# A change to a kernel

A Trainium2 kernel in raw Bass. Each change is traced through the code before it is run; then its result is given, and at the end why.

## The inputs

From the reference program:

~~~python
kernel_name = 'mk_adj_resnorm_d4_adj_r2_85d72c'
~~~

The reference program's inputs, by name, type and shape:

~~~text
x: float32 [8, 1024, 128]
adj: float32 [1024, 1024]
L0_gnn_g_w: float32 [257]
L0_gnn_g_b: float32 []
L0_gnn_weight: float32 [128, 128]
L0_gnn_bias: float32 [128]
L1_gnn_w: float32 [128, 128]
L1_gnn_a_src: float32 [128]
L1_gnn_a_dst: float32 [128]
L2_gnn_Theta1: float32 [640, 128]
L2_gnn_bias: float32 [128]
L3_gnn_weight_1: float32 [128, 128, 7]
~~~

## The kernel

This version passes the check below. Parts that the changes do not touch are left out, as marked.

~~~python
from contextlib import ExitStack
import concourse.bass as bass
from concourse import mybir
ALU = mybir.AluOpType
ACT = mybir.ActivationFunctionType
F32 = mybir.dt.float32
F32R = mybir.dt.float32r
BF16 = mybir.dt.bfloat16
P = 128
S = 2
EPS = 1e-5
SLOPE = 0.2
FAR = -1e30
def gnn_kernel(
# ... lines 15 to 20 left out
    b_rel: bass.AP,
# ... lines 22 to 24 left out
    theta: bass.AP,
# ... lines 26 to 28 left out
):
    B, N, D = x.shape
    NB = N // P
    PAIRS = B // S
    K_CHEB = theta.shape[0] // D
    K_CONV = w_conv.shape[2]
    assert D == P and w_att.shape == (D, D) and K_CHEB == 5 and K_CONV == 7 and NB == 8
    x_v = x.rearrange("(q s) (ib p) d -> q s p ib d", s=S, p=P)
    out_v = out.rearrange("(q s) (ib p) d -> q s p ib d", s=S, p=P)
    adj_v = adj.rearrange("(nb p) w -> nb p w", p=P)
    adj_c = adj.rearrange("(nb p) (wb c) -> wb p nb c", p=P, c=P)
    early = nc.dram_tensor("after_relation", (B, N, D), F32, kind="Internal").ap()
    early_v = early.rearrange("(q s) (ib p) d -> q s p ib d", s=S, p=P)
    mid = nc.dram_tensor("after_attention", (B, N, D), F32, kind="Internal").ap()
    mid_v = mid.rearrange("(q s) (ib p) d -> q s p ib d", s=S, p=P)
    dst_row = nc.dram_tensor("dst_row", (S, N), F32, kind="Internal").ap()
    shift_row = nc.dram_tensor("shift_row", (S, 2, N), F32, kind="Internal").ap()
    def wait(eng, sem, value):
        if not isinstance(value, int) or value > 0:
            eng.wait_ge(sem, value)
    ctx = ExitStack()
    with ctx:
        def sb(name, shape, dt=F32, c=ctx):
            return c.enter_context(nc.sbuf_tensor(name, shape, dt))
        def psum(name, shape, c=ctx):
            return c.enter_context(nc.psum_tensor(name, shape, F32))
        def sem(name, c=ctx):
            return c.enter_context(nc.semaphore(name))
        at_hi = sb("at_hi", [P, NB, N], F32R)
        at_lo = sb("at_lo", [P, NB, N], F32R)
        ident = sb("ident", [P, P])
        eps_t = sb("eps_t", [P, S * NB])
        half_t = sb("half_t", [P, S * NB])
# ... lines 62 to 69 stand in the diff
            w1 = sb("w1", [P, D + 2], F32, c12)
# ... lines 71 to 77 stand in the diff
                att_w_t = sb("att_w_t", [P, D], F32, c)
                a_sd = sb("a_sd", [P, 2], F32, c)
                tp = psum("tp", [P, 4, 512], c)
                tw = psum("tw", [P, 512], c)
                td = psum("td", [P, 512], c)
                adj_in = [sem(f"adj_in{n}", c) for n in range(NB)]
                w_in = sem("w_in", c)
                g_in = sem("g_in", c)
                att_in = sem("att_in", c)
                zeroed = sem("zeroed", c)
                made = sem("made", c)
                t_ready = sem("t_ready", c)
                hi_done = sem("hi_done", c)
                lo_done = sem("lo_done", c)
                wt_ready = sem("wt_ready", c)
                wt_done = sem("wt_done", c)
                wsd_ready = sem("wsd_ready", c)
                block = c.enter_context(nc.Block())
                @block.sync
                def _(sp):
                    for n in range(NB):
                        sp.dma_start(a_in[:, n, :], adj_v[n]).then_inc(adj_in[n], 16)
                    for s in range(S):
                        sp.dma_start(xin[:, :, s, :], x_v[0, s]).then_inc(x_in[s], 16)
                    sp.dma_start(w0[:, 0:D], w_rel).then_inc(w_in, 16)
                    col = g_w.rearrange("(n a) -> n a", a=1)
                    sp.dma_start(w0[:, D:D + 1], col[D:2 * D, :]).then_inc(w_in, 16)
# ... lines 105 to 121 stand in the diff
                @block.tensor
                def _(pe):
                    pe.wait_ge(made, 1)
                    pe.wait_ge(att_in, 64)
                    nc.tensor.transpose(tw[:, 0:P], w1[:, 0:D], ident[:]).then_inc(wt_ready, 1)
                    for h in range(2):
                        for jb in range(NB):
                            u = h * NB + jb
                            if u >= 4:
                                pe.wait_ge(lo_done, u - 3)
                            for k in range(4):
                                ib = h * 4 + k
                                if jb == 0:
                                    pe.wait_ge(adj_in[ib], 16)
                                last = nc.tensor.transpose(tp[:, u % 4, k * P:(k + 1) * P],
                                                           a_in[:, ib, jb * P:(jb + 1) * P], ident[:])
                            last.then_inc(t_ready, 1)
                    pe.wait_ge(wt_done, 1)
                    nc.tensor.matmul(td[:, 0:2], att_w_t[:], a_sd[:], start=True, stop=True).then_inc(wsd_ready, 1)
                @block.scalar
                def _(act):
                    act.dma_start(w1[:, 0:D], w_att).then_inc(att_in, 16)
# ... lines 144 to 147 left out
                    nc.scalar.activation(att_w_t[:], tw[:, 0:P], ACT.Copy).then_inc(wt_done, 1)
                    for u in range(2 * NB):
                        h, jb = u // NB, u % NB
                        act.wait_ge(t_ready, u + 1)
                        nc.scalar.activation(at_hi[:, jb, h * 512:(h + 1) * 512], tp[:, u % 4, :],
                                             ACT.Copy).then_inc(hi_done, 1)
                    act.wait_ge(wsd_ready, 1)
                    nc.scalar.activation(w1[:, D:D + 2], td[:, 0:2], ACT.Copy)
                @block.vector
                def _(dve):
                    def mask(n):
                        dve.wait_ge(adj_in[n], 16)
                        nc.vector.tensor_scalar(mask_n[:, n, :], a_in[:, n, :], 0.0, FAR, ALU.is_le, ALU.mult)
                    for n in range(NB // 2):
                        mask(n)
                    for u in range(2 * NB):
# ... lines 164 to 168 left out
                        nc.vector.tensor_tensor(at_lo[:, jb, half], tp[:, u % 4, :],
                                                at_hi[:, jb, half].bitcast(F32), ALU.subtract).then_inc(lo_done, 1)
            with ExitStack() as c:
# ... lines 172 to 181 left out
                row = sb("row", [P, S, D], F32, c)
# ... lines 183 to 198 left out
                e_sd = sb("e_sd", [P, S, NB, 2], F32, c)
                e_d2 = sb("e_d2", [P, S, NB], F32, c)
                e_d8 = sb("e_d8", [P, S, NB], F32, c)
# ... lines 202 to 210 left out
                RING = 5
# ... lines 212 to 216 left out
                U_T, U_V, U_S, U_Y, U_H = 0, 4, 10, 11, 19
# ... lines 218 to 229 left out
                stored = [sem(f"stored{s}", c) for s in range(S)]
                x1_in = [sem(f"x1_in{s}", c) for s in range(S)]
                dst_out = sem("dst_out", c)
                dst_in = sem("dst_in", c)
# ... lines 234 to 250 left out
                def _(sp):
                    def dst_to_row(p, s):
                        sp.wait_ge(freed["a"], p * REL["a"] + order[U_H + 5 * s + 4])
                        sp.dma_start(dst_row[s].rearrange("(ib p) -> p ib", p=P), e_sd[:, s, :, 1],
                                     allow_slow_non_contiguous=True).then_inc(dst_out, 16)
                    def spread_dst(p, s):
                        sp.wait_ge(dst_out, p * (16 * S) + (16 * s + 16))
                        sp.dma_start(dst_bc[:], dst_row[s].partition_broadcast(P)).then_inc(dst_in, 16)
# ... lines 259 to 263 left out
                    def spread_shift(p, s):
                        sp.wait_ge(shift_out, p * (32 * S) + (32 * s + 32))
                        for k in range(2):
                            sp.dma_start(shift_bc[:, s, k, :],
                                         shift_row[s, k].partition_broadcast(P)).then_inc(shift_in[s], 16)
                    def store(p, s):
                        sp.wait_ge(x2_ready[s], p + 1)
                        sp.dma_start(mid_v[p, s], x1[:, s, :, :]).then_inc(stored[s], 16)
# ... lines 272 to 276 left out
                    def residual(p, s):
                        wait(sp, stored[s], p * 16)
# ... lines 279 to 283 left out
                    def steady(p, more):
# ... lines 285 to 290 left out
                        spread_dst(p + 1, 0)
                        store(p, 0)
                        residual(p + 1, 0)
                        dst_to_row(p + 1, 1)
                        shift_to_row(p + 1, 0)
                        spread_dst(p + 1, 1)
                        spread_shift(p + 1, 0)
                        store(p, 1)
                        residual(p + 1, 1)
                    reload(1)
                    save(0)
                    for s in range(S):
                        residual(0, s)
                    dst_to_row(0, 0)
                    spread_dst(0, 0)
                    dst_to_row(0, 1)
                    shift_to_row(0, 0)
                    spread_dst(0, 1)
                    spread_shift(0, 0)
                    with sp.Fori(0, PAIRS - 2) as p:
                        steady(p, True)
# ... lines 312 to 317 stand in the diff
                        store(PAIRS - 1, s)
                    for s in range(S):
                        sp.wait_ge(stored[s], 16 * PAIRS)
                @block.tensor
                def _(pe):
                    def bank(p, u):
                        before = u - RING
                        if before < 0:
                            before = before + SLOTS
                            p = p - 1
                        if before == UNITS:
                            before -= RING
                        if not (isinstance(p, int) and p < 0):
                            wait(pe, freed[kinds[before]], p * REL[kinds[before]] + order[before])
                        return u % RING
                    def transposes(p, u, s, src):
                        for half in range(2):
                            if src is x0:
                                pe.wait_ge(x1_ready[s], p * 2 + (half + 1))
                            b = bank(p, u + half)
                            for k in range(4):
                                last = nc.tensor.transpose(ring[:, b, k * P:(k + 1) * P],
                                                           src[:, half * 4 + k, s, :], ident[:])
                            last.then_inc(unit_ready, 1)
                    def project(p, u, u_t, s, w):
                        wait(pe, freed["a"], p * REL["a"] + order[u_t + 1])
                        for g, (b0, n) in enumerate(GROUPS):
                            b = bank(p, u + g)
                            for k in range(n):
                                last = nc.tensor.matmul(v_view(b, n)[:, k, :], x_t[:, s, (b0 + k) * P:(b0 + k + 1) * P],
# ... lines 348 to 385 left out
                    def attend(p, s, b0, b1):
                        if b0 == 0:
                            pe.wait_ge(att_free, p * S + (s + 1))
                        for jb in range(b0, b1):
# ... lines 390 to 405 left out
                    with pe.Fori(0, PAIRS - 1) as p:
# ... lines 407 to 418 left out
                    for s in range(S):
                        attend(PAIRS - 1, s, 0, NB)
                @block.scalar
                def _(act):
                    def copy_t(p, u, s, total=False):
                        for half in range(2):
                            act.wait_ge(unit_ready, p * UNITS + (u + half + 1))
                            nc.scalar.activation(x_t[:, s, half * 512:(half + 1) * 512], ring[:, (u + half) % RING, :],
                                                 ACT.Copy,
                                                 accum_out=x_sum[:, s, half:half + 1] if total else None
                                                 ).then_inc(freed["a"], 1)
                    def relation(p):
                        for s in range(S):
                            copy_t(p, U_T + 2 * s, s, total=True)
                        for s in range(S):
                            for g, (b0, n) in enumerate(GROUPS):
                                u = U_V + 3 * s + g
                                act.wait_ge(unit_ready, p * UNITS + (u + 1))
                                src = v_view(u % RING, n)[:, :, 0:D]
                                nc.scalar.activation(v_f[:, b0:b0 + n, s, :], src, ACT.Copy)
                                nc.scalar.activation(v_hi[:, b0:b0 + n, s, :], src, ACT.Copy,
                                                     scale=w_r[:, 0:1]).then_inc(v_hi_done, 1)
                    def heads(p, s):
                        u = U_H + 5 * s
                        for g, (b0, n) in enumerate(GROUPS):
                            act.wait_ge(unit_ready, p * UNITS + (u + 2 + g + 1))
                            src = v_view((u + 2 + g) % RING, n)
                            nc.scalar.activation(h_ext[:, s, b0:b0 + n, 0:D], src[:, :, 0:D], ACT.Copy)
                            nc.scalar.activation(e_sd[:, s, b0:b0 + n, :], src[:, :, D:D + 2],
                                                 ACT.Copy).then_inc(freed["a"], 1)
# ... lines 449 to 461 left out
                    def expo(p, s, b0, b1):
                        for jb in range(b0, b1):
                            act.wait_ge(masked, p * (S * NB) + (s * NB + jb + 1))
                            nc.scalar.activation(pt[:, jb % TILES, :], pt[:, jb % TILES, :], ACT.Exp,
                                                 bias=e_d2[:, s, jb:jb + 1]).then_inc(exp_done, 1)
                    def steady(p, more):
                        expo(p, 0, 0, NB)
                        norm0(p + 1, 0)
                        copy_t(p + 1, U_H, 0)
                        expo(p, 1, 0, 1)
                        heads(p + 1, 0)
                        expo(p, 1, 1, 2)
                        norm0(p + 1, 1)
                        expo(p, 1, 2, 4)
                        norm1(p, 0)
                        copy_t(p + 1, U_H + 5, 1)
                        expo(p, 1, 4, NB)
                        heads(p + 1, 1)
                        if more:
                            relation(p + 2)
                        norm1(p, 1)
# ... lines 483 to 489 stand in the diff
                    with act.Fori(0, PAIRS - 2) as p:
                        steady(p, True)
                    steady(PAIRS - 2, False)
                    expo(PAIRS - 1, 0, 0, NB)
                    expo(PAIRS - 1, 1, 0, 4)
                    norm1(PAIRS - 1, 0)
                    expo(PAIRS - 1, 1, 4, NB)
                    norm1(PAIRS - 1, 1)
                @block.vector
                def _(dve):
                    count = [0]
                    def link(ins):
                        count[0] += 1
                        ins.then_inc(step, 1)
                        dve.wait_ge(step, count[0])
                    def restart():
                        dve.sem_clear(step)
                        count[0] = 0
                    def project(p):
                        for s in range(S):
                            for g, (b0, n) in enumerate(GROUPS):
                                u = U_V + 3 * s + g
                                src = v_view(u % RING, n)
                                dve.wait_ge(v_hi_done, p * (2 * 3) + (s * 3 + g + 1))
                                nc.vector.scalar_tensor_tensor(
                                    out=v_lo[:, b0:b0 + n, s, :], in0=src[:, :, 0:D], scalar=w_r[:, 0:1],
                                    in1=v_hi[:, b0:b0 + n, s, :].bitcast(F32), op0=ALU.mult, op1=ALU.subtract)
                                nc.vector.tensor_copy(s_j[:, b0:b0 + n, s, :], src[:, :, D + 1:D + 2]).then_inc(freed["d"], 1)
                    def sums(p):
                        dve.wait_ge(unit_ready, p * UNITS + (U_S + 1))
                        src = ring[:, U_S % RING, :].rearrange("p (k s d) -> p k s d", k=2, s=S)
# ... lines 521 to 527 stand in the diff
                    def row_sum(p, ib):
                        u = U_Y + ib
                        if ib == 0:
                            wait(dve, saved, p * (16 * S))
                        dve.wait_ge(unit_ready, p * UNITS + (u + 1))
                        nc.vector.tensor_tensor(x0[:, ib, :, :], ring[:, u % RING, 0:S * D].rearrange("p (s d) -> p s d", s=S),
                                                row[:], ALU.add).then_inc(freed["d"], 1)
                    def row_stats(p, ib):
                        dve.wait_ge(freed["d"], p * REL["d"] + order[U_Y + ib])
                        for s in range(S):
# ... lines 538 to 550 stand in the diff
                                                            in1=z_t[:, s, :], op0=ALU.mult, op1=ALU.max))
                        nc.vector.tensor_tensor(shift[:, s, 0, :], src, m_t[:, s, :], ALU.subtract)
                        nc.vector.scalar_tensor_tensor(out=shift[:, s, 1, :], in0=src, scalar=SLOPE, in1=m_t[:, s, :],
                                                       op0=ALU.mult, op1=ALU.subtract).then_inc(shift_ready, 1)
                    def leaky(p, s, jb):
                        if jb == 0:
                            dve.wait_ge(shift_in[s], p * 32 + 32)
                        dve.wait_ge(tile_free, p * (S * NB) + (s * NB + jb + 1))
                        nc.vector.scalar_tensor_tensor(out=pt[:, jb % TILES, :], in0=shift_bc[:, s, 0, :],
                                                       scalar=e_d8[:, s, jb:jb + 1], in1=shift_bc[:, s, 1, :],
                                                       op0=ALU.add, op1=ALU.max).then_inc(leaky_done, 1)
                    def mask(p, s, jb):
                        tile = pt[:, jb % TILES, :]
                        dve.wait_ge(leaky_done, p * (S * NB) + (s * NB + jb + 1))
                        nc.vector.tensor_tensor(tile, tile, mask_t[:, jb, :], ALU.add).then_inc(masked, 1)
                    def scores(p, s, b0, b1):
                        for jb in range(b0, b1 + 1):
                            if jb < b1:
                                leaky(p, s, jb)
                            if jb > b0:
                                mask(p, s, jb - 1)
                    def finish(p, s):
                        dve.wait_ge(tile_free, p * (S * NB) + (s * NB + NB + TILES))
                        dve.wait_ge(x1_in[s], p * 16 + 16)
                        for g, (b0, n) in enumerate(GROUPS):
                            src = att[:, g, 0:n * (D + 1)].rearrange("p (k c) -> p k c", c=D + 1)
                            last = nc.vector.reciprocal(r_den[:, b0:b0 + n], src[:, :, D])
                        link(last)
                        for g, (b0, n) in enumerate(GROUPS):
                            for k in range(n):
                                last = nc.vector.scalar_tensor_tensor(
                                    out=x1[:, s, b0 + k, :], in0=att[:, g, k * (D + 1):k * (D + 1) + D],
                                    scalar=r_den[:, b0 + k:b0 + k + 1], in1=x1[:, s, b0 + k, :], op0=ALU.mult, op1=ALU.add)
                        last.then_inc(att_free, 1)
                        dve.wait_ge(att_free, p * S + (s + 2))
                        for ib in range(NB):
                            last = nc.vector.bn_stats(stats1[:, ib, :], x1[:, s, ib, :])
                        last.then_inc(stats1_ready, 1)
                    project(0)
                    sums(0)
                    for ib in range(NB):
                        row_sum(0, ib)
                        row_stats(0, ib)
# ... lines 594 to 601 stand in the diff
                        sums(p + 1)
                        maximum(p, 1)
                        for n in range(NB // 2):
                            leaky(p, 0, n + 2)
                            row_sum(p + 1, 2 * n)
                            mask(p, 0, n + 2)
                            row_stats(p + 1, 2 * n)
                            if n == NB // 2 - 1:
                                scores(p, 0, 6, 7)
                            row_sum(p + 1, 2 * n + 1)
                            row_stats(p + 1, 2 * n + 1)
                        scores(p, 0, 7, NB)
                        scores(p, 1, 0, 2)
                        finish(p, 0)
                        scores(p, 1, 2, NB)
                        maximum(p + 1, 0)
                        if more:
                            project(p + 2)
                        finish(p, 1)
                        restart()
                    with dve.Fori(0, PAIRS - 2) as p:
                        steady(p, True)
                    steady(PAIRS - 2, False)
                    scores(PAIRS - 1, 0, 0, 2)
                    maximum(PAIRS - 1, 1)
                    scores(PAIRS - 1, 0, 2, NB)
                    scores(PAIRS - 1, 1, 0, 2)
                    finish(PAIRS - 1, 0)
                    scores(PAIRS - 1, 1, 2, NB)
                    finish(PAIRS - 1, 1)
                @block.gpsimd
                def _(pool):
                    def link(ins):
                        ins.then_inc(pool_step, 1)
                        pool.wait_ge(pool_step, 1)
                        pool.sem_clear(pool_step)
                    def root(st, rs, nm, done):
                        tt = pool.tensor_tensor
                        tt(apart[:], st[:, :, 1], st[:, :, 4], ALU.subtract)
                        tt(within[:], st[:, :, 2], st[:, :, 5], ALU.add)
                        link(tt(means[:], st[:, :, 1], st[:, :, 4], ALU.add))
                        tt(within_e[:], within[:], four[:, 1, :], ALU.add)
                        link(tt(apart2[:], apart[:], apart[:], ALU.mult))
                        link(tt(between[:], apart2[:], four[:, 0, :], ALU.mult))
                        link(tt(dev[:], within_e[:], between[:], ALU.add))
                        link(tt(root_dev[:], dev[:], half_t[:, 0:NB], ALU.pow))
                        tt(rs, root_dev[:], four[:, 2, :], ALU.mult)
                        link(tt(m_rs[:], means[:], root_dev[:], ALU.mult))
                        tt(nm, m_rs[:], four[:, 3, :], ALU.mult).then_inc(done, 1)
# ... lines 651 to 653 left out
                            root(stats[:, s, :, :], rs0[:, s, :], nm0[:, s, :], nm0_ready)
                    def finish(p, s):
                        pool.wait_ge(stats1_ready, p * S + (s + 1))
                        root(stats1[:], rs1[:], nm1[:], nm1_ready)
                    for n, value in enumerate((D / 4, D * EPS, D ** 0.5, -D ** 0.5 / 2)):
                        last = pool.memset(four[:, n, :], value)
                    link(last)
                    relation(0)
                    with pool.Fori(0, PAIRS - 1) as p:
                        relation(p + 1)
                        for s in range(S):
                            finish(p, s)
                    for s in range(S):
                        finish(PAIRS - 1, s)
        with ExitStack() as c:
            a_hi = sb("a_hi", [P, NB, N], F32R, c)
            a_lo = sb("a_lo", [P, NB, N], F32R, c)
            STAGE = 3
            a_in = sb("a_part", [P, STAGE, NB, P], F32, c)
            xb = sb("xb", [P, NB, S, D], F32, c)
            x_t = sb("x_t3", [P, NB, S, D], F32, c)
# ... lines 675 to 681 stand in the diff
            stats = sb("stats3", [P, 2, S, 6], F32, c)
            mv = sb("mv3", [P, 2, S, 2], F32, c)
            var_e = sb("var_e3", [P, 2, S], F32, c)
            rs = sb("rs3", [P, 2, S], F32, c)
            RING = 8
            ring = psum("ring3", [P, RING, 512], c)
            HOPS = (2, 3)
            kinds, base = [], []
            for hops in HOPS:
                base.append(len(kinds))
                kinds += ["a"] * (NB // 2) + ["d"] * (NB * (1 + hops))
            UNITS = len(kinds)
            assert UNITS % RING == 0
            REL = {k: kinds.count(k) for k in "ad"}
            order = [kinds[:u + 1].count(kinds[u]) for u in range(UNITS)]
            SPLITS = NB * sum(HOPS)
# ... lines 698 to 704 stand in the diff
            bias_in = sem("bias_in", c)
            copied = sem("copied", c)
            unit_ready = sem("unit_ready3", c)
            freed = {"a": sem("freed_by_scalar3", c), "d": sem("freed_by_vector3", c)}
            split_hi = sem("split_hi", c)
            mv_ready = sem("mv_ready3", c)
            rs_ready = sem("rs_ready3", c)
            normed = sem("normed", c)
            stored = sem("stored3", c)
            step = sem("step3", c)
            pool_step = sem("pool_step3", c)
            block = c.enter_context(nc.Block())
            BLOCKS = len(HOPS) * NB
            @block.sync
            def _(sp):
# ... lines 720 to 729 stand in the diff
                    if n >= STAGE:
                        sp.wait_ge(a_lo_done, n - STAGE + 1)
                    sp.dma_start(a_in[:, n % STAGE, :, :], adj_c[n]).then_inc(adj_in[n % STAGE], 16)
                with sp.Fori(0, PAIRS - 1) as q:
# ... lines 734 to 741 stand in the diff
                    before = u - RING
                    if before < 0:
                        before, q = before + UNITS, q - 1
                    if not (isinstance(q, int) and q < 0):
                        wait(pe, freed[kinds[before]], q * REL[kinds[before]] + order[before])
                    return u % RING
                def times_w(q, b, ib, w, start):
                    for s in range(S):
                        last = nc.tensor.matmul(ring[:, b, s * D:(s + 1) * D], x_t[:, ib, s, :], w,
                                                start=start, stop=(start or s == S - 1))
                    return last
                def layer(q, n, src, a_h, a_l, w):
                    u = base[n]
                    def transposes(t):
                        if n == 0 and t == 0:
                            pe.wait_ge(mid_in, q * (16 * S) + 16 * S)
                        if n == 1:
                            pe.wait_ge(normed, q * BLOCKS + (2 * t + 2))
                        b = bank(q, u + t)
                        for k in range(2):
                            for s in range(S):
                                last = nc.tensor.transpose(ring[:, b, (k * S + s) * P:(k * S + s + 1) * P],
                                                           src[:, 2 * t + k, s, :], ident[:])
# ... lines 765 to 768 left out
                    if isinstance(q, int) and q == 0:
                        pe.wait_ge((w2_ready, w3_ready)[n], 1)
# ... lines 771 to 773 left out
                        b = bank(q, u + ib)
                        times_w(q, b, ib, w[:, 0, :], True).then_inc(unit_ready, 1)
                    for hop in range(HOPS[n]):
                        u += NB
                        for ib in range(NB):
                            if isinstance(q, int) and q == 0 and n == 0 and hop == 0:
                                pe.wait_ge(a_lo_done, ib + 1)
                            b = bank(q, u + ib)
                            for jb in range(NB):
                                if ib == 0:
                                    wait(pe, freed["d"], q * REL["d"] + order[u - NB + jb])
                                for k, (a, z) in enumerate(((a_h, z_hi), (a_h, z_lo), (a_l, z_hi))):
                                    nc.tensor.matmul(ring[:, b, 0:S * D], a[:, jb, ib * P:(ib + 1) * P],
                                                     z[:, hop % 2, jb, :, :].rearrange("p s d -> p (s d)"),
                                                     start=(jb == 0 and k == 0), stop=False)
                            times_w(q, b, ib, w[:, hop + 1, :], False).then_inc(unit_ready, 1)
                def pair(q):
                    layer(q, 0, xin, a_hi, a_lo, w2)
                    layer(q, 1, xb, at_hi, at_lo, w3)
                pair(0)
                with pe.Fori(1, PAIRS) as q:
# ... lines 795 to 800 stand in the diff
                        act.wait_ge(unit_ready, q * UNITS + (u + t + 1))
                        nc.scalar.activation(x_t[:, 2 * t:2 * t + 2, :, :].rearrange("p k s d -> p (k s d)"),
# ... lines 803 to 826 stand in the diff
                with act.Fori(1, PAIRS) as q:
                    pair(q)
            @block.vector
            def _(dve):
                count = [0]
                def link(ins):
                    count[0] += 1
                    ins.then_inc(step, 1)
                    dve.wait_ge(step, count[0])
                def weights():
                    dve.wait_ge(theta_in, 16)
                    th = w_all[:, 0:K_CHEB * D].rearrange("p (k o) -> p k o", o=D)
                    nc.vector.tensor_tensor(w2[:, 1, :], th[:, 1, :], th[:, 3, :], ALU.add)
                    link(nc.vector.tensor_tensor(w2[:, 0, :], th[:, 2, :], th[:, 4, :], ALU.add))
                    link(nc.vector.tensor_tensor(w2[:, 2, :], th[:, 0, :], w2[:, 0, :], ALU.subtract))
                    nc.vector.tensor_scalar(w2[:, 0, :], w2[:, 0, :], 2.0, None, ALU.mult).then_inc(w2_ready, 1)
                    dve.wait_ge(conv_in, 16)
                    cv = w_all[:].rearrange("p (o k) -> p k o", k=K_CONV)
                    nc.vector.tensor_copy(w3[:, 3, :], cv[:, 0, :])
                    for k in range(3):
                        last = nc.vector.tensor_tensor(w3[:, 2 - k, :], cv[:, 1 + k, :], cv[:, 4 + k, :], ALU.add)
                    last.then_inc(w3_ready, 1)
                def stats_of(ib):
                    for s in range(S):
                        last = nc.vector.bn_stats(stats[:, ib % 2, s, :], xb[:, ib, s, :])
                    link(last)
                    for s in range(S):
                        last = nc.vector.bn_aggr(mv[:, ib % 2, s, :], stats[:, ib % 2, s, :])
                    last.then_inc(mv_ready, 1)
                def norm(q, n, ib):
                    dve.wait_ge(rs_ready, q * BLOCKS + (n * NB + ib + 1))
                    for s in range(S):
# ... lines 859 to 881 stand in the diff
                        dve.wait_ge(unit_ready, q * UNITS + (u + ib + 1))
                        got = ring[:, (u + ib) % RING, 0:S * D].rearrange("p (s d) -> p s d", s=S)
                        if n == 0:
                            nc.vector.tensor_tensor(y_t[:], got, bias2[:], ALU.add).then_inc(freed["d"], 1)
                            dve.wait_ge(freed["d"], q * REL["d"] + order[u + ib])
                            link(nc.vector.scalar_tensor_tensor(out=xb[:, ib, :, :].rearrange("p s d -> p (s d)"),
                                                                in0=y_t[:].rearrange("p s d -> p (s d)"), scalar=0.0,
                                                                in1=xb[:, ib, :, :].rearrange("p s d -> p (s d)"),
                                                                op0=ALU.max, op1=ALU.add))
                        else:
                            nc.vector.tensor_tensor(xb[:, ib, :, :], got, xb[:, ib, :, :], ALU.add).then_inc(freed["d"], 1)
                            dve.wait_ge(freed["d"], q * REL["d"] + order[u + ib])
                        stats_of(ib)
                        if ib > 0:
                            norm(q, n, ib - 1)
                    norm(q, n, NB - 1)
                def pair(q):
                    layer(q, 0)
                    layer(q, 1)
                    dve.sem_clear(step)
                    count[0] = 0
# ... lines 903 to 905 left out
                with dve.Fori(1, PAIRS) as q:
                    pair(q)
            @block.gpsimd
            def _(pool):
                def roots(q):
                    for n in range(BLOCKS):
                        k = n % 2
                        pool.wait_ge(mv_ready, q * BLOCKS + (n + 1))
                        pool.tensor_tensor(var_e[:, k, :], mv[:, k, :, 1], eps_t[:, 0:S], ALU.add).then_inc(pool_step, 1)
# ... lines 915 to 917 left out
                with pool.Fori(0, PAIRS) as q:
# ... lines 919 to 940 left out
~~~

## The check

Each version is built for the chip and then run in the instruction-level simulator with its race detector on. The run must end, and the outputs must be finite and agree with the reference within bounds. A version can fail by a data race, a semaphore race, a deadlock, NaN or inf, wrong values, a read of memory that it has not written, or a refusal by the build. The simulator fills memory that was never written with NaN and refuses most reads of bytes that still belong to an earlier tile.

## Change 1, to the kernel above

~~~diff
--- before.py
+++ after.py
@@ -62,8 +62,9 @@
         xin = sb("xin", [P, NB, S, D])
         x_in = [sem(f"x_in{s}") for s in range(S)]
         mid_in = sem("mid_in")
+        w_all = sb("w_all", [P, K_CONV * D])
+        theta_in = sem("theta_in")
         with ExitStack() as c12:
-            ones = sb("ones", [P, P], F32, c12)
             mask_n = sb("mask_n", [P, NB, N], BF16, c12)
             mask_t = sb("mask_t", [P, NB, N], BF16, c12)
             w0 = sb("w0", [P, D + 2], F32, c12)
@@ -71,7 +72,7 @@
             w_r = sb("w_r", [P, 1], F32, c12)
             gb = sb("gb", [P, 1], F32, c12)
             g_i = sb("g_i", [P, 1], F32, c12)
-            bias0 = sb("bias0", [P, S, D], F32, c12)
+            bias0 = sb("bias0", [P, D], F32, c12)
             h_ext = sb("h_ext", [P, S, NB, D + 1], F32, c12)
             with ExitStack() as c:
                 a_in = sb("a_in", [P, NB, N], F32, c)
@@ -105,17 +106,15 @@
                     sp.dma_start(w0[:, D + 1:D + 2], col[0:D, :]).then_inc(w_in, 16)
                     sp.dma_start(w_r[:], g_w[2 * D:2 * D + 1].partition_broadcast(P)).then_inc(w_in, 16)
                     sp.dma_start(gb[:], g_b.rearrange("(a b) -> a b", a=1)[0].partition_broadcast(P)).then_inc(w_in, 16)
-                    for s in range(S):
-                        sp.dma_start(bias0[:, s, :], b_rel.partition_broadcast(P)).then_inc(w_in, 16)
+                    sp.dma_start(bias0[:], b_rel.partition_broadcast(P)).then_inc(w_in, 16)
                     sp.dma_start(g_i[:], col[D:2 * D, :]).then_inc(w_in, 16)
-                    sp.wait_ge(w_in, 16 * (6 + S))
+                    sp.wait_ge(w_in, 16 * 7)
                 @block.gpsimd
                 def _(pool):
                     pool.memset(ident[:], 0.0).then_inc(zeroed, 1)
                     pool.wait_ge(zeroed, 1)
                     pool.affine_select(out=ident[:], in_=ident[:], compare_op=ALU.not_equal, fill=1.0,
                                        base=0, pattern=[[-1, P]], channel_multiplier=1).then_inc(made, 1)
-                    pool.memset(ones[:], 1.0)
                     pool.memset(eps_t[:], EPS)
                     pool.memset(half_t[:], -0.5)
                     pool.memset(h_ext[:, :, :, D:D + 1], 1.0)
@@ -312,6 +311,8 @@
                     steady(PAIRS - 2, False)
                     shift_to_row(PAIRS - 1, 1)
                     spread_shift(PAIRS - 1, 1)
+                    sp.dma_start(w_all[:, 0:K_CHEB * D].rearrange("p (k o) -> p k o", o=D),
+                                 theta.rearrange("(k f) o -> f k o", f=D)).then_inc(theta_in, 16)
                     for s in range(S):
                         sp.dma_start(xin[:, :, s, :], mid_v[0, s]).then_inc(mid_in, 16)
                     for s in range(S):
@@ -483,7 +484,6 @@
                     relation(0)
                     for s in range(S):
                         norm0(0, s)
-                    for s in range(S):
                         copy_t(0, U_H + 5 * s, s)
                         heads(0, s)
                     relation(1)
@@ -521,7 +521,8 @@
                         for t in range(S):
                             nc.vector.scalar_tensor_tensor(out=mix[:, t, :], in0=src[:, 0, t, :], scalar=g_i[:, 0:1],
                                                            in1=ident[:], op0=ALU.mult, op1=ALU.add)
-                        link(nc.vector.tensor_tensor(row[:], src[:, 1, :, :], bias0[:], ALU.add))
+                        link(nc.vector.tensor_tensor(row[:], src[:, 1, :, :],
+                                                     bias0[:].unsqueeze(1).broadcast_to([P, S, D]), ALU.add))
                         nc.vector.scalar_tensor_tensor(out=row[:], in0=src[:, 0, :, :], scalar=gb[:, 0:1],
                                                        in1=row[:], op0=ALU.mult, op1=ALU.add).then_inc(freed["d"], 1)
                         dve.wait_ge(freed["d"], p * REL["d"] + order[U_S])
@@ -538,13 +539,16 @@
                             last = nc.vector.bn_stats(stats[:, s, ib, :], x0[:, ib, s, :])
                         if ib == NB - 1:
                             last.then_inc(stats0_ready, 1)
-                    def maximum(p, s):
-                        dve.wait_ge(dst_in, p * (16 * S) + (16 * s + 16))
-                        nc.vector.tensor_scalar(e_d2[:, s, :], e_sd[:, s, :, 1], SLOPE, None, ALU.mult)
-                        nc.vector.tensor_scalar(e_d8[:, s, :], e_sd[:, s, :, 1], 1.0 - SLOPE, None, ALU.mult)
-                        for ib in range(NB):
+                    def maximum(p, s, b0=0, b1=NB):
+                        if b0 == 0:
+                            dve.wait_ge(dst_in, p * (16 * S) + (16 * s + 16))
+                            nc.vector.tensor_scalar(e_d2[:, s, :], e_sd[:, s, :, 1], SLOPE, None, ALU.mult)
+                            nc.vector.tensor_scalar(e_d8[:, s, :], e_sd[:, s, :, 1], 1.0 - SLOPE, None, ALU.mult)
+                        for ib in range(b0, b1):
                             link(nc.vector.tensor_tensor_reduce(junk[:], mask_n[:, ib, :], dst_bc[:], 1.0,
                                                                 3 * FAR, ALU.add, ALU.max, top[:, s, ib:ib + 1]))
+                        if b1 < NB:
+                            return
                         src = e_sd[:, s, :, 0]
                         link(nc.vector.tensor_tensor(z_t[:, s, :], src, top[:, s, :], ALU.add))
                         link(nc.vector.scalar_tensor_tensor(out=m_t[:, s, :], in0=z_t[:, s, :], scalar=SLOPE,
@@ -594,8 +598,9 @@
                     for jb in range(NB):
                         nc.vector.tensor_scalar(mask_t[:, jb, :], at_hi[:, jb, :].bitcast(F32), 0.0, FAR,
                                                 ALU.is_le, ALU.mult)
-                    maximum(0, 0)
+                    maximum(0, 0, 0, 4)
                     project(1)
+                    maximum(0, 0, 4, NB)
                     restart()
                     def steady(p, more):
                         scores(p, 0, 0, 2)
@@ -675,7 +680,6 @@
             z_hi = sb("z_hi", [P, 2, NB, S, D], F32R, c)
             z_lo = sb("z_lo", [P, 2, NB, S, D], F32R, c)
             y_t = sb("y_t3", [P, S, D], F32, c)
-            w_all = sb("w_all", [P, K_CONV * D], F32, c)
             w2 = sb("w2", [P, 3, D], F32, c)
             w3 = sb("w3", [P, 4, D], F32, c)
             bias2 = sb("bias2", [P, S, D], F32, c)
@@ -698,7 +702,6 @@
             adj_in = [sem(f"adj_part{n}", c) for n in range(STAGE)]
             a_hi_done = sem("a_hi_done", c)
             a_lo_done = sem("a_lo_done", c)
-            theta_in = sem("theta_in", c)
             conv_in = sem("conv_in", c)
             w2_ready = sem("w2_ready", c)
             w3_ready = sem("w3_ready", c)
@@ -720,10 +723,10 @@
                 def load_x(q):
                     for s in range(S):
                         sp.dma_start(xin[:, :, s, :], mid_v[q, s]).then_inc(mid_in, 16)
-                def store(q):
-                    sp.wait_ge(normed, q * BLOCKS + BLOCKS)
-                    for s in range(S):
-                        sp.dma_start(out_v[q, s], xb[:, :, s, :]).then_inc(stored, 16)
+                def store(q, b0=0, b1=NB):
+                    sp.wait_ge(normed, q * BLOCKS + (BLOCKS - NB + b1))
+                    for s in range(S):
+                        sp.dma_start(out_v[q, s][:, b0:b1, :], xb[:, b0:b1, s, :]).then_inc(stored, 16)
                 for s in range(S):
                     sp.dma_start(bias2[:, s, :], b_cheb.partition_broadcast(P)).then_inc(bias_in, 16)
                 for n in range(NB):
@@ -734,8 +737,9 @@
                     sp.wait_ge(copied, q + 1)
                     load_x(q + 1)
                     store(q)
-                store(PAIRS - 1)
-                sp.wait_ge(stored, 16 * S * PAIRS)
+                store(PAIRS - 1, 0, NB - 2)
+                store(PAIRS - 1, NB - 2, NB)
+                sp.wait_ge(stored, 16 * S * (PAIRS + 1))
             @block.tensor
             def _(pe):
                 def bank(q, u):
@@ -795,6 +799,10 @@
                     pair(q)
             @block.scalar
             def _(act):
+                def split_graph(i):
+                    act.wait_ge(adj_in[i % STAGE], 16 * (i // STAGE + 1))
+                    nc.scalar.activation(a_hi[:, :, i * P:(i + 1) * P], a_in[:, i % STAGE, :, :],
+                                         ACT.Copy).then_inc(a_hi_done, 1)
                 def layer(q, n):
                     u = base[n]
                     for t in range(NB // 2):
@@ -803,24 +811,23 @@
                                              ring[:, (u + t) % RING, :], ACT.Copy).then_inc(freed["a"], 1)
                     u += NB // 2
                     for k in range(HOPS[n]):
+                        opening = isinstance(q, int) and q == 0 and n == 0 and k == 0
                         for ib in range(NB):
+                            if opening and ib == NB // 2:
+                                split_graph(0)
                             act.wait_ge(unit_ready, q * UNITS + (u + ib + 1))
                             nc.scalar.activation(z_hi[:, k % 2, ib, :, :].rearrange("p s d -> p (s d)"),
                                                  ring[:, (u + ib) % RING, 0:S * D], ACT.Copy).then_inc(split_hi, 1)
                         u += NB
-                        if isinstance(q, int) and q == 0 and n == 0 and k == 0:
-                            for i in range(NB):
-                                act.wait_ge(adj_in[i % STAGE], 16 * (i // STAGE + 1))
-                                nc.scalar.activation(a_hi[:, :, i * P:(i + 1) * P], a_in[:, i % STAGE, :, :],
-                                                     ACT.Copy).then_inc(a_hi_done, 1)
+                        if opening:
+                            for i in range(1, NB):
+                                split_graph(i)
                         if n == 0 and k == 0:
                             wait(act, stored, q * (16 * S))
                             nc.scalar.activation(xb[:], xin[:], ACT.Copy).then_inc(copied, 1)
                 def pair(q):
                     layer(q, 0)
                     layer(q, 1)
-                act.dma_start(w_all[:, 0:K_CHEB * D].rearrange("p (k o) -> p k o", o=D),
-                              theta.rearrange("(k f) o -> f k o", f=D)).then_inc(theta_in, 16)
                 act.wait_ge(w2_ready, 1)
                 act.dma_start(w_all[:], w_conv.rearrange("i o k -> i (o k)")).then_inc(conv_in, 16)
                 pair(0)
@@ -859,23 +866,28 @@
                         last = nc.vector.tensor_scalar(xb[:, ib, s, :], xb[:, ib, s, :], mv[:, ib % 2, s, 0:1],
                                                        rs[:, ib % 2, s:s + 1], ALU.subtract, ALU.mult)
                     last.then_inc(normed, 1)
+                def split_graph(i):
+                    dve.wait_ge(a_hi_done, i + 1)
+                    nc.vector.tensor_tensor(a_lo[:, :, i * P:(i + 1) * P], a_in[:, i % STAGE, :, :],
+                                            a_hi[:, :, i * P:(i + 1) * P].bitcast(F32),
+                                            ALU.subtract).then_inc(a_lo_done, 1)
                 def layer(q, n):
                     u = base[n] + NB // 2
                     done = NB * sum(HOPS[:n])
                     for k in range(HOPS[n]):
+                        opening = isinstance(q, int) and q == 0 and n == 0 and k == 0
                         for ib in range(NB):
+                            if opening and ib == NB // 2:
+                                split_graph(0)
                             dve.wait_ge(split_hi, q * SPLITS + (done + k * NB + ib + 1))
                             nc.vector.tensor_tensor(z_lo[:, k % 2, ib, :, :].rearrange("p s d -> p (s d)"),
                                                     ring[:, (u + ib) % RING, 0:S * D],
                                                     z_hi[:, k % 2, ib, :, :].rearrange("p s d -> p (s d)").bitcast(F32),
                                                     ALU.subtract).then_inc(freed["d"], 1)
                         u += NB
-                        if isinstance(q, int) and q == 0 and n == 0 and k == 0:
-                            for i in range(NB):
-                                dve.wait_ge(a_hi_done, i + 1)
-                                nc.vector.tensor_tensor(a_lo[:, :, i * P:(i + 1) * P], a_in[:, i % STAGE, :, :],
-                                                        a_hi[:, :, i * P:(i + 1) * P].bitcast(F32),
-                                                        ALU.subtract).then_inc(a_lo_done, 1)
+                        if opening:
+                            for i in range(1, NB):
+                                split_graph(i)
                     for ib in range(NB):
                         if n == 0 and ib == 0:
                             dve.wait_ge(copied, q + 1)
~~~

### Trace

1. Hunks in order.
 - Outer scope gains `w_all` [P, 896] F32 and `theta_in`; `ones` goes; `bias0` shrinks from [P, S, D] to [P, D].
 - First block, sync: one `bias0` DMA instead of two, and the `w_in` wait becomes 16*7. First block, Pool: `pool.memset(ones[:], 1.0)` goes.
 - Second block, sync: the theta DMA into `w_all` is added.
 - Second block, Scalar prologue: `norm0(0, s)`, `copy_t`, `heads` now run per s.
 - Second block, Vector: `bias0` is broadcast in `sums`; `maximum` takes b0, b1; the prologue runs `project(1)` between its halves.
 - Third block: inner `w_all` and `theta_in` go; `store` takes a block range and the last pair's store is split; Scalar and Vector take `split_graph(0)` after four z blocks; the Scalar theta DMA goes.

2. Space. `w_all` takes 896*4 = 3584 bytes per partition. In the third block it only changes scope, so that total is unchanged. In the second block the change is +3584 - 512 (`ones`) - 512 (half of `bias0`) = +2560 bytes. Does that still fit? The declarations of `pt`, `v_hi`, `shift_bc` and others are left out, so the total cannot be formed. This stays a residual doubt. The first block swaps the same amounts, and its visible large buffers are `at_hi` and `at_lo` (64 KiB), `a_in` (32 KiB), two masks (32 KiB), `xin` (8 KiB) and `h_ext` (about 8 KiB), so it has room.

3. `ones` and `bias0`. Does any reader of `ones` remain? No printed line reads it; its only printed use was the memset, which carried no increment. The only printed reader of `bias0` is `sums`. Its new operand, `bias0[:].unsqueeze(1).broadcast_to([P, S, D])`, is an SBUF read with a zero step in a free dimension, with partitions still from dim 0. `src[:, 1, :, :]` is the instruction's one PSUM input. Both operands and `row` are [P, 2, 128], and each s gets the same 128 values that two DMAs loaded before.

4. `w_in` count. The DMAs are w_rel, col[D:2D], col[0:D], w_r, gb, bias0 and g_i: seven, total 112 = 16*7. The old count was eight, 16*(6+2). The wait demands the full count, so no partial arrival can meet it.

5. Theta. The DMA writes `w_all[:, 0:640]` from sync in the second block and increments `theta_in` to 16. Does anything else touch those bytes first? No earlier printed line writes `w_all`, and as an outer tensor it shares no bytes with the inner buffers. In the third block `dve.wait_ge(theta_in, 16)` precedes the reads. The Trainium skill's DMA page says only the full 16 means that all data has landed, and one DMA feeds this semaphore. The conv DMA overwrites `w_all` after `act.wait_ge(w2_ready, 1)`, which follows the reads of `th`. The read, write and overwrite chain is complete, even if the DMA outlasts its block.

6. Scalar prologue. New order: norm0(0,0), copy_t(0,19,0), heads(0,0), norm0(0,1), copy_t(0,24,1), heads(0,1). Can heads(0,0) wait on something that needs norm0(0,1)? It waits for `unit_ready` 22, 23 and 24, meaning units 21 to 23. Those need units 19 and 20 transposed after `x1_ready[0]`, then `freed["a"]` from copy_t(0,19,0). Their banks were held by units 14 to 18, which Vector's `row_sum` frees. The PE prologue is left out, but `unit_ready` is one counter of units in index order, so s = 1's units 24 and 25 must follow 21 to 23. `norm0` is therefore not needed for s = 1 before heads(0,0). `freed["a"]` increments keep their order, and `steady` already uses the same per-s order.
 Sync's residual work may need both halves of x1, but up to `heads(0,1)` nothing that Scalar waits for needs the later `dst_to_row`, so no ring of waits forms there.

7. Split maximum. maximum(0,0,0,4) waits `dst_in` 16, writes e_d2 and e_d8, runs ib 0..3 with links, and returns because 4 < 8. `project(1)` follows; then maximum(0,0,4,8) runs ib 4..7 and the tail, ending with `shift_ready`. Columns 0 to 3 of `top` persist, and each is linked before use.
 Can `dst_bc` be overwritten between the halves? Sync issues `spread_dst(0, 1)` only after `shift_to_row(0, 0)`; that body is left out, but its name and the semaphore point to a wait on `shift_ready`, which comes from the second half. The old code relied on the same ordering.
 Can `e_sd[:, 0]` change? The next heads for s = 0 is `heads(p + 1, 0)` in `steady`, after `expo(0,0,...)`, which needs `masked` from `scores`, after the prologue. No.
 Deadlock: `project(1)` waits v_hi_done 7..12, from `relation(1)` on Scalar after heads(0,1). The PE units involved need freed counts from `heads`, `copy_t` and `project`; unit 9 needs unit 4, freed earlier in the same `project(1)`. Nothing on that path reads shift. The `step` counter runs on through both halves and `restart()` follows the second, so values and clear stay in one program order.

8. Store split. `store(PAIRS - 1, 0, 6)` waits normed (PAIRS-1)*16 + 16 - 8 + 6 = +14. Layer 0 contributes 8 and layer 1's norms of ib 0..5 contribute six, so the blocks read are finished. Vector then still writes ib 6 and 7, disjoint from `xb[:, 0:6]`. The second store waits +16 and reads 6:8. `store(q)` with defaults waits +16 as before. Shapes are [128, 6, 128] and [128, 2, 128] on both sides.
 `stored` totals 32*(PAIRS-1) + 64 = 32*(PAIRS+1), matching 16*S*(PAIRS+1). Could the added increments meet Scalar's `wait(act, stored, q * (16 * S))` early? At q = PAIRS-1 that asks for all earlier stores, and the last stores are issued only after normed values that depend on the `xb` copy behind that wait. So no.

9. `split_graph(0)`. Scalar at ib = 4 waits `adj_in[0]` 16; sync issues n = 0, 1, 2 without waiting on `a_lo_done`. Vector at ib = 4 waits `a_hi_done` 1, which Scalar gives after its z_hi blocks 0..3. PE's eight first-hop input units 4 to 11 need banks freed by units 0 to 3 at most, and not `a_lo_done`, so no cycle closes. Then i = 1..7 follow: i = 3 needs adj_in[0] at 32, whose DMA waits a_lo_done 1; i = 7 uses slot 1 at 48 and needs a_lo_done 5. Each slot has at most one DMA in flight, since the next waits for the previous split. PE still waits `a_lo_done` ib + 1 before reading column block ib. In the `Fori`, q is no int and `opening` is false. `freed["d"]` and `split_hi` keep unit order, since the split increments neither.

10. Weighing. The riskiest new access is the early store of `xb[:, 0:6]` beside Vector's norms of 6 and 7, closed by the normed value +14. Next is `dst_bc` between the halves, closed by the sync order behind shift. What remains is the space sum of the second block with its 2560 extra bytes, and unseen uses of `ones`. The printed lines show no fault, so the forecast is that the version passes.

Verdict before the run: it passes the check (chance of passing: 84 in 100).

### Result

The version passed the check.

## Why change 1 passed

A near version failed with a data race:

~~~text
RaceCondition: Single-core race (core 0)
READ(w_all) without proper synchronization with prior op WRITE(w_all) that updates conv_in to 16, but this READ only waited on conv_in >= 0. The prior op is SDMA packets on HWDGE queue of Activation (qActDynamicHW) engines 0,1,2,3,4,5,6,7,8,9,10,11,12,13,14,15 (#4 on engine 0).
Prior Instruction I-5711 : ACT DMACopy out=[dt.float32@w_all_set:[[896, 128], [1, 896]]] in=[dt.float32@in_L3_gnn_weight_1_dram_set:[[896, 128], [1, 896]]] queue=qActDynamicHW mode=Copy oob_is_err=True cce_op=AluOpType.bypass single_packet=False ant_dge_precooked=True  update:S[conv_in]+=16
[cut]
~~~

From that version to this one:

~~~diff
--- before.py
+++ after.py
@@ -599,6 +599,7 @@
                         nc.vector.tensor_scalar(mask_t[:, jb, :], at_hi[:, jb, :].bitcast(F32), 0.0, FAR,
                                                 ALU.is_le, ALU.mult)
-                    maximum(0, 0)
+                    maximum(0, 0, 0, 4)
                     project(1)
+                    maximum(0, 0, 4, NB)
                     restart()
                     def steady(p, more):
@@ -828,4 +829,5 @@
                     layer(q, 0)
                     layer(q, 1)
+                act.wait_ge(w2_ready, 1)
                 act.dma_start(w_all[:], w_conv.rearrange("i o k -> i (o k)")).then_inc(conv_in, 16)
                 pair(0)
~~~

The change could most easily have broken at `w_all`, one buffer that serves two loads. Theta now arrives in columns 0:640 through sync, and w_conv later overwrites all 896 columns through Scalar's queue.

Two waits order this. `dve.wait_ge(theta_in, 16)` precedes Vector's reads of `th`. `act.wait_ge(w2_ready, 1)` holds the conv DMA until the last multiplication into `w2`, which comes after every read of `th` in Vector's program. The theta write is thereby ordered too, through `theta_in`, the reads and `w2_ready`.

The change removes the Scalar theta DMA directly above that wait and keeps the wait. The near version lacks it, so `act.dma_start(w_all[:], ...)` can run while Vector still reads theta. The message names that DMA, I-5711, and a READ(w_all) that waited only on `conv_in >= 0`. The reader is likely one of the reads of `th` in `weights()`, since the reads of `cv` follow `dve.wait_ge(conv_in, 16)`; the message does not name it.

The deciding rule comes from code and message: where one engine reads a buffer and another engine's queue reloads it, with no barrier between, the buffer may be reloaded only after a semaphore that follows its last read. The DMA skill page supports taking the full 16 as arrival.

On a chip. No chip run of this version is shown, and a pass in the simulator leaves that open.

The trace in hindsight. Step 5 decided it: it names `act.wait_ge(w2_ready, 1)`, "which follows the reads of `th`", the very line that the near version lacks. Recounted: seven `w_in` DMAs give 112; `normed` is +14; `stored` ends at 32*(PAIRS+1); unit 9 reuses the bank of unit 4.

Step 2 left the space sum open, and the passing build settles it. Step 7 rested on the left-out body of `shift_to_row`, and step 6 on the left-out PE prologue; the pass settles both orders in the simulator. Step 10 ranked the early store of `xb` as riskiest; the near run shows a failure at the reload of `w_all` instead.

To carry over. When a load moves to another queue or block and its buffer is later reloaded, check that the reload still waits on a semaphore raised after the last read of the first contents, not only that each reader waits for its own load.
